# A change to a kernel

A Trainium2 kernel in raw Bass. Each change is traced through the code before it is run; then its result is given, and at the end why.

## The inputs

From the reference program:

~~~python
kernel_name = 'mk_vit_tower_cls_d1_tok_img1024_r4_6bd7bc'
~~~

The reference program's inputs, by name, type and shape:

~~~text
x: float32 [8, 5, 128, 128]
cls_tok: float32 [1, 1, 256]
L0_tok_W: float32 [320, 256]
L0_tok_gamma: float32 [256]
L0_attn_w_qkv: float32 [768, 256]
L0_attn_w_out: float32 [256, 256]
L0_attn_b_out: float32 [256]
L0_ffn_gamma: float32 [256]
L0_ffn_beta: float32 [256]
L0_ffn_router_w: float32 [8, 256]
L0_ffn_W1: float32 [8, 256, 1024]
L0_ffn_W2: float32 [8, 1024, 256]
~~~

## The kernel

This version passes the check below. Parts that the changes do not touch are left out, as marked.

~~~python
from contextlib import ExitStack
import concourse.bass as bass
import numpy as np
from concourse import mybir
F32 = mybir.dt.float32
BF16 = mybir.dt.bfloat16
I32 = mybir.dt.int32
ALU = mybir.AluOpType
ACT = mybir.ActivationFunctionType
AX = mybir.AxisListType
P = 128
B, C, IMG = 8, 5, 128
PATCH = 8
GRID = IMG // PATCH
D = 256
NTOK = GRID * GRID + 1
ROWS = B * NTOK
HEADS, HD = 16, 16
E, F = 8, 1024
KC = D // P
FT = 107
NFEAT = C * PATCH * PATCH
CUT = [0, FT, NFEAT - FT]
TT = NTOK + 1
OC = (TT + 31) // 32 * 32
KT = TT // 3
BANK = 512
TILES = GRID
EPS = 1e-5
TEMP = 1.5
SLOTS = (2 * ROWS + E * (P - 1)) // P
QPART = [0, 0, 1, 1, 0, 2]
KPART = [0, 1, 0, 1, 2, 0]
SPLIT = HD * len(QPART)
MROWS = 3
LEAD = 8
INIT = 7
PRE = 2
LOADS = 2 * len(QPART)
T_VM, T_DUMMY, T_IDHI, T_IDLO, T_VALID, T_INV, T_DESC, T_J128, T_I128, T_I40, T_RESET = (
    0, 1, 2, 19, 36, 53, 70, 78, 95, 223, 263)
T_END = T_RESET + E * 17
def shape_tables():
# ... lines 44 to 49 left out
    sin = (np.sin(ang)[lane % (HD // 2)] * sign[:, None]).astype(np.float32)
    eye = np.eye(P, dtype=np.float32)
    tri = np.triu(np.ones((P, P), np.float32), 1)
    tab = np.zeros((P, T_END), np.float32)
# ... lines 54 to 68 left out
    tab[:, T_RESET:T_END] = np.tile(np.arange(17) != 0, E)
    return cos, sin, eye, tri, tab
class Steps:
    def __init__(self, eng, sem, apart=None):
        self.eng, self.sem, self.n, self.turn, self.apart = eng, sem, 0, 0, apart
    def done(self, ins, apart=None):
        ins.then_inc(self.sem, 1)
        self.n += 1
        wait(self.eng, self.sem, self.turn + self.n, apart or self.apart)
    def enter(self, turn, per):
        self.turn, self.start, self.per = turn * per, self.n, per
    def leave(self, turns):
        assert self.n - self.start == self.per, (self.n, self.start, self.per)
        self.n, self.turn = self.start + self.per * turns, 0
def wait(eng, sem, value, apart=None):
    if not isinstance(value, int) or value > 0:
        eng.wait_ge(sem, value)
        if apart is not None and not isinstance(value, int):
            eng.sem_inc(apart, 1)
def vit_block(nc, x, cls_tok, tok_w, tok_gamma, w_qkv, w_out, b_out, f_gamma, f_beta, router_w, w1, w2,
              cos_in, sin_in, eye_in, tri_in, tab_in, out):
    ctx = ExitStack()
    base = [(nc.sbuf_base + 63) // 64 * 64]
    def at(name, shape, dt, offset):
        return nc.alloc_sbuf_tensor_at(name, shape, dt, offset=offset)
    def size(shape, dt):
        n = 1
        for s in shape[1:]:
            n *= s
        return (n * (2 if dt == BF16 else 4) + 31) // 32 * 32
    class Region:
        def __init__(self, start):
            self.end = start
        def add(self, name, shape, dt=F32):
            t = at(name, shape, dt, self.end)
            self.end += size(shape, dt)
            return t
    with ctx:
        keep = Region(base[0])
        h_tok = keep.add("h_tok", [P, 17, D])
        eye = keep.add("eye", [P, P])
        eyeb = keep.add("eyeb", [P, P], BF16)
        trib = keep.add("trib", [P, P], BF16)
        onesb = keep.add("onesb", [P, P], BF16)
        tab = keep.add("tab", [P, T_END])
        gam_t = keep.add("gam_t", [P, D])
        bout = keep.add("bout", [P, D])
        gam_f = keep.add("gam_f", [P, D])
# ... lines 117 to 151 left out
        tri_f = su.add("tri_f", [P, P])
        wt = su.add("wt", [FT, 3, D])
        xs = su.add("xs", [P, 2, NFEAT])
        xt = su.add("xt", [FT, 2, 3, P])
        zs = su.add("zs", [P, 2, D])
        assert su.end <= ao.end
# ... lines 158 to 190 left out
        W_EXPERT = KC * F * 4
# ... lines 192 to 197 left out
        EARLY = range(first, first + 3)
        OVER_AO = range(first)
        BEHIND = range(first + 3, E)
# ... lines 201 to 218 left out
        mneg = ov.add("mneg", [KT, 2, 3, 4])
        mres = ov.add("mres", [KT, 3, 4])
        mpt = ov.add("mpt", [KT, 2, 3, 3, 4], BF16)
        mtb = ov.add("mtb", [12, 2, TT], BF16)
        assert ov.end <= nc.sbuf_usable_end
        s_ps = ctx.enter_context(nc.psum_tensor("s_ps", [P, 2 * BANK], F32))
        st_ps = [ctx.enter_context(nc.psum_tensor(f"st_ps{i}", [P, 2 * BANK], F32)) for i in range(2)]
        o_ps = ctx.enter_context(nc.psum_tensor("o_ps", [P, BANK], F32))
        m_ps = ctx.enter_context(nc.psum_tensor("m_ps", [P, BANK], F32))
        bank = [s_ps[:, 0:BANK], s_ps[:, BANK:], st_ps[0][:, 0:BANK], st_ps[0][:, BANK:],
                st_ps[1][:, 0:BANK], st_ps[1][:, BANK:], o_ps[:, :], m_ps[:, :]]
        split_rows = nc.dram_tensor("split_rows", [3, 4, P, TT], BF16).ap()
        xn_rows = nc.dram_tensor("xn_rows", [ROWS, D], F32).ap()
        xn_tiles = xn_rows[0:TILES * P].rearrange("(p w) d -> p w d", w=TILES)
        def sem(name):
            return ctx.enter_context(nc.semaphore(name))
        sp_passed, pool_passed, dve_passed = sem("sp_passed"), sem("pool_passed"), sem("dve_passed")
        tok_in = sem("tok_in")
        warm_ready = sem("warm_ready")
        raw_in = sem("raw_in")
        small_in = sem("small_in")
        w_early_in = sem("w_early_in")
        w_late_in = sem("w_late_in")
        pool_step, dve_step, act_step = sem("pool_step"), sem("dve_step"), sem("act_step")
        setup_ready = sem("setup_ready")
        setup_read = sem("setup_read")
        raw_ready = sem("raw_ready")
        init_done = sem("init_done")
        pt_cleared, qs_cleared = sem("pt_cleared"), sem("qs_cleared")
        xs_ready, tok_turned, xt_ready, tok_proj, h_raw = (
            sem("xs_ready"), sem("tok_turned"), sem("xt_ready"), sem("tok_proj"), sem("h_raw"))
        bn1_done, bn2_done, normed, gamma_done = sem("bn1_done"), sem("bn2_done"), sem("normed"), sem("gamma_done")
        stats1, stats2, rstd1, rstd2 = sem("stats1"), sem("stats2"), sem("rstd1"), sem("rstd2")
        z_ready, z_turned, zt_written = sem("z_ready"), sem("z_turned"), sem("zt_written")
        zt_done = sem("zt_done")
        proj_ready, rot_in, x_ready, p1_ready, r_ready, p2_ready, rot_done = (
            sem("proj_ready"), sem("rot_in"), sem("x_ready"), sem("p1_ready"), sem("r_ready"),
# ... lines 256 to 263 left out
        st_ready, exp_done, pv_done, o_read, ob_ready, norm_done = (
            sem("st_ready"), sem("exp_done"), sem("pv_done"), sem("o_read"), sem("ob_ready"), sem("norm_done"))
        bias_added = sem("bias_added")
        oa_ready, op_ready, h1_ready, u_ready, xa_ready, xg_done = (
            sem("oa_ready"), sem("op_ready"), sem("h1_ready"), sem("u_ready"), sem("xa_ready"), sem("xg_done"))
        bn3_done, bn4_done = sem("bn3_done"), sem("bn4_done")
        stats3, stats4, rstd3, rstd4 = sem("stats3"), sem("stats4"), sem("rstd3"), sem("rstd4")
        base_ready, xn_ready, xn_turned, xnt_ready, lg_ready, lg_read = (
            sem("base_ready"), sem("xn_ready"), sem("xn_turned"), sem("xnt_ready"), sem("lg_ready"), sem("lg_read"))
        xn_out, acc_out = [sem("xn_out0"), sem("xn_out1")], sem("acc_out")
        ro_d, ex_ready, mask_ready, rank_ready, oh_ready, wp_ready, wv_ready, list_ready, route_done = (
            sem("ro_d"), sem("ex_ready"), sem("mask_ready"), sem("rank_ready"), sem("oh_ready"),
            sem("wp_ready"), sem("wv_ready"), sem("list_ready"), sem("route_done"))
        xg_in = [sem("xg_in0"), sem("xg_in1")]
        x_turned, xgt_ready, w1_ready, g1_ready, silu_done, g2_ready, y_ready, y_added = (
            sem("x_turned"), sem("xgt_ready"), sem("w1_ready"), sem("g1_ready"), sem("silu_done"),
            sem("g2_ready"), sem("y_ready"), sem("y_added"))
        gid_ready = sem("gid_ready")
        TOK_DMAS = 8 + 3 + 3
        RAW_DMAS = 4
        SMALL_DMAS = 6
        zt_b = zt[:, :, :].rearrange("p k (b t) -> p k b t", t=TT)
        zt_grid = zt_b[:, :, :, 1:NTOK].rearrange("p k b (h w) -> p k b h w", w=GRID)
        at_b = attn_t[:, :, :].rearrange("p g (b t) -> p g b t", t=TT)
        at_grid = at_b[:, :, :, 1:NTOK].rearrange("p g b (h w) -> p g b h w", w=GRID)
        def has_s_kind(kind, j):
            return kind != "first" if j < LEAD else kind != "last"
        def s_of(b, j):
            return (b, j + LEAD) if j < LEAD else (b + 1, j - LEAD)
        def misc_uses(b, kind):
            uses = []
            if kind != "first":
                uses += [(1, "mt", b, 1), (5, "mt", b, 2), (9, "mt", b, 3)]
            if kind == "loop":
                uses += [(0, "p", b + 2, 0), (4, "p", b + 2, 1), (8, "p", b + 2, 2), (12, "p", b + 2, 3)]
            if kind != "last":
                uses += [(13, "mt", b + 1, 0)]
            if kind in ("loop", "short"):
                uses += [(6, "v", b + 1, 0), (10, "v", b + 1, 1), (14, "v", b + 1, 2)]
            return sorted(uses, key=lambda u: u[0])
        def read_of(use):
            _, what, b, n = use
            s, per = {"p": (rot_in, 4), "v": (v_written, 3), "mt": (mt_copied, 4)}[what]
            return s, b * per + n + 1
        def before(b, kind):
            if kind == "first":
                return (0, "v", 0, 2)
            if isinstance(b, int) and b == 0:
                return (13, "mt", 0, 0)
            return (14, "v", b, 2)
        FIRST_BANKS = [[2, 3, 4, 5], [0, 1, 6, 7]]
        PASSES = (B - 4) // 2
# ... lines 316 to 328 left out
        def has_before(b):
            return not isinstance(b, int) or b > 0
        STEP0, STEP_PASSES = 3, 2
        OH_CUTS = ((0, 9), (9, 17), (17, 26), (26, 34))
        def all_steps(eng, body, step=None, per=0):
            for s in range(STEP0):
                body(s, s % 2)
            with eng.Fori(0, STEP_PASSES, 1) as i:
                if step is not None:
                    step.enter(i, 2 * per)
                body(2 * i + STEP0, STEP0 % 2)
                body(2 * i + (STEP0 + 1), (STEP0 + 1) % 2)
                if step is not None:
                    step.leave(STEP_PASSES)
            for s in range(STEP0 + 2 * STEP_PASSES, 12):
                body(s, s % 2)
        def some(w, count=TILES):
            return not isinstance(w, int) or 0 <= w < count
        def rows(w):
            return B if isinstance(w, int) and w == TILES else P
        def pair_end(pair):
            return min(2 * pair + 2, TILES + 1) if isinstance(pair, int) else 2 * pair + 2
        def tile_pairs(eng, t0, t1, body):
            if t0 < 2:
                body(t0, t0 % 2)
                body(t0 + 1, (t0 + 1) % 2)
                t0 += 2
            if t0 < t1:
                with eng.Fori(0, (t1 - t0) // 2, 1) as i:
                    body(2 * i + t0, t0 % 2)
                    body(2 * i + (t0 + 1), (t0 + 1) % 2)
        ot_b = ot[:, :].rearrange("p (c i) -> p c i", i=32)
        oq_b = oq[:, :].rearrange("p (c i) -> p c i", i=32)
        block = ctx.enter_context(nc.Block())
        @block.sync
        def _(sp):
            for b in range(B):
                sp.dma_start(xin[b * GRID:(b + 1) * GRID, :, :, :].rearrange("p (c r) w q -> p c (r w q)", c=C),
                             x[b].rearrange("c (h r) w -> h c (r w)", r=PATCH)).then_inc(tok_in, 16)
            sp.dma_start(wt[:, 0, :], tok_w[0:FT, :]).then_inc(tok_in, 16)
            sp.dma_start(wt[:, 1, :], tok_w[FT:2 * FT, :]).then_inc(tok_in, 16)
            sp.wait_ge(init_done, 1)
            sp.dma_start(wt[1:FT, 2, :], tok_w[2 * FT:NFEAT, :]).then_inc(tok_in, 16)
            w1_v = w1.rearrange("e (k p) f -> p e k f", p=P)
            w2_v = w2.rearrange("e (k p) d -> p e k d", p=P)
            for e in EARLY:
                sp.dma_start(w1_sb[:, e, :, :], w1_v[:, e, :, :]).then_inc(w_early_in, 16)
            def store_split(bb):
                wait(sp, rot_done, 4 * (bb + 1), apart=sp_passed)
                wait(sp, stack_in, 16 * LOADS * bb)
                sp.dma_start(split_rows.rearrange("r c p t -> p r c t"), parts[:, :, :, :]).then_inc(split_out, 16)
            def load_stack(bb, par, cold):
                wait(sp, split_out, 16 * (bb + 1), apart=sp_passed)
                if not cold:
                    wait(sp, st_ready, HEADS * (bb - 1) + 1)
                    wait(sp, s_ready, HEADS * (bb - 1) + 1)
                for dst, c0, pick in ((qs, 0, QPART), (ks, 2, KPART)):
                    src = split_rows[:, c0:c0 + 2, :, :].rearrange("r c (h i) t -> r i (c h) t", i=HD)
                    for r, part in enumerate(pick):
                        sp.dma_start(dst[r * HD:(r + 1) * HD, par, :, :], src[part]).then_inc(stack_in, 16)
            def max_rows(bb, par, g):
                wait(sp, mt_copied, 4 * bb + g + 1)
                for r in range(MROWS):
                    sp.dma_start(qs[SPLIT + r:SPLIT + r + 1, par, 4 * g:4 * g + 4, :],
                                 mtb[4 * r:4 * r + 4, g % 2, :]).then_inc(mrow_in[g], 16)
            def turn(b, par, kind):
                if kind != "first":
                    max_rows(b, par, 1)
                    if kind != "last":
                        load_stack(b + 1, 1 - par, False)
                    max_rows(b, par, 2)
                    max_rows(b, par, 3)
                if kind != "last":
                    max_rows(b + 1, 1 - par, 0)
                if kind == "loop":
                    store_split(b + 2)
            store_split(0)
            load_stack(0, 0, True)
            store_split(1)
            all_turns(sp, turn)
            sp.wait_ge(norm_done, PRE + 4 * B)
            sp.wait_ge(proj_ready, 4 * B)
            W2_AHEAD = 1
            for e in BEHIND:
                sp.dma_start(w1_sb[:, e, :, :], w1_v[:, e, :, :]).then_inc(w_late_in, 16)
            for e in range(E):
                if e >= W2_AHEAD:
                    sp.wait_ge(op_ready, 2 * (e - W2_AHEAD) + 2)
                sp.dma_start(w2_sb[:, e, :, :], w2_v[:, e, :, :]).then_inc(w_late_in, 16)
            sp.wait_ge(oa_ready, TILES + 1)
            for e in OVER_AO:
                sp.dma_start(w1_sb[:, e, :, :], w1_v[:, e, :, :]).then_inc(w_late_in, 16)
            sp.wait_ge(base_ready, TILES + 1)
            for b in range(B):
                sp.dma_start(out[b * NTOK + 1:(b + 1) * NTOK, :].rearrange("(h w) d -> h w d", w=GRID),
                             h_tok[b * GRID:(b + 1) * GRID, 0:TILES, :]).then_inc(acc_out, 16)
            sp.dma_start(out[0:ROWS, :].rearrange("(b n) d -> b n d", n=NTOK)[:, 0, :], h_tok[0:B, TILES, :]).then_inc(acc_out, 16)
            sp.dma_start(out[ROWS:ROWS + P, :], h_tok[:, 0, :]).then_inc(acc_out, 16)
            sp.wait_ge(acc_out, 16 * (B + 2))
            sp.wait_ge(y_added, 16 * SLOTS)
        @block.gpsimd
        def _(pool):
            step = Steps(pool, pool_step, apart=pool_passed)
            pool.memset(wt[:, 2, :], 0.0).then_inc(init_done, 1)
            for n, (ap, value) in enumerate(((mhalf[:, :], -0.5), (onesb[:, :], 1.0), (ks[SPLIT:P, :, :, :], 1.0),
                                             (vv[:, :, :, :, :], 1.0), (lgt[:, :, :], 0.0))):
                pool.wait_ge(init_done, n + 1)
                pool.memset(ap, value).then_inc(init_done, 1)
            def rstd(n, pair, q, ready, shift):
                p, m = (B, 1) if isinstance(pair, int) and pair == TILES // 2 else (P, 2)
                sl = slice(2 * q, 2 * q + m)
                step.done(pool.tensor_scalar(rs[n][0:p, sl], mv[n][0:p, sl, 1], EPS, None, ALU.add))
                last = pool.tensor_tensor(out=rs[n][0:p, sl], in0=rs[n][0:p, sl], in1=mhalf[0:p, 0:m], op=ALU.pow)
                if shift:
                    step.done(last)
                    step.done(pool.tensor_scalar(nb[n][0:p, sl], mv[n][0:p, sl, 0], -1.0, None, ALU.mult))
                    last = pool.tensor_tensor(out=nb[n][0:p, sl], in0=nb[n][0:p, sl], in1=rs[n][0:p, sl], op=ALU.mult)
                last.then_inc(ready, 1)
                wait(pool, ready, pair + 1, apart=pool_passed)
            def tokens_step(s, q):
# ... lines 449 to 453 left out
                for k in range(2):
                    w = 2 * s + k - 2
                    if some(w):
                        wait(pool, normed, w + 1, apart=pool_passed)
                        pool.tensor_tensor(out=h_tok[:, w, :], in0=h_tok[:, w, :], in1=gam_t[:, :],
                                           op=ALU.mult).then_inc(gamma_done, 1)
                        wait(pool, gamma_done, w + 1, apart=pool_passed)
# ... lines 461 to 464 left out
            def turn_rot(bb, c):
                wait(pool, rot_in, 4 * bb + c + 1)
                s = c
                step.done(pool.tensor_tensor(out=rot2[:, s, :], in0=rot2[:, s, :], in1=sin[:, :], op=ALU.mult))
                pool.tensor_tensor(out=rot1[:, s, :], in0=rot1[:, s, :], in1=rot2[:, s, :],
                                   op=ALU.add).then_inc(x_ready, 1)
            def rest1(bb, c):
                wait(pool, p1_ready, 4 * bb + c + 1)
                wait(pool, x_ready, 4 * bb + c + 1)
                s = c
                pool.tensor_tensor(out=rot2[:, s, :], in0=rot1[:, s, :], in1=parts[:, 0, c, :],
                                   op=ALU.subtract).then_inc(r_ready, 1)
            def rest2(bb, c):
                wait(pool, p2_ready, 4 * bb + c + 1)
                s = c
                pool.tensor_tensor(out=parts[:, 2, c, :], in0=rot2[:, s, :], in1=parts[:, 1, c, :],
                                   op=ALU.subtract).then_inc(rot_done, 1)
            def max_parts(bb, g):
                s = g % 2
                wait(pool, s_read, HEADS * bb + 4 * g + 4, apart=pool_passed)
                wait(pool, mt_ready, 4 * bb + g - 1, apart=pool_passed)
                step.done(pool.tensor_scalar(mneg[:, s, :, :], mx[:, s, :, :], -1.0, None, ALU.mult))
                step.done(pool.tensor_copy(mpt[:, s, :, 0, :], mneg[:, s, :, :]))
                step.done(pool.tensor_tensor(out=mres[:, :, :], in0=mneg[:, s, :, :], in1=mpt[:, s, :, 0, :], op=ALU.subtract))
                step.done(pool.tensor_copy(mpt[:, s, :, 1, :], mres[:, :, :]))
                pool.tensor_tensor(out=mpt[:, s, :, 2, :], in0=mres[:, :, :], in1=mpt[:, s, :, 1, :],
                                   op=ALU.subtract).then_inc(mp_ready, 1)
            PER_TURN = 4 + 4 * 4
# ... lines 493 to 510 left out
            pool.tensor_scalar(vv[0:KT, :, 2, :, HD:32], vv[0:KT, :, 2, :, HD:32], tab[0:KT, T_VM:T_VM + 1], None,
                               ALU.mult).then_inc(init_done, 1)
            for bb in range(2):
                for c in range(4):
# ... lines 515 to 517 left out
            def norms_step(s, q):
                for k in range(2):
                    w = 2 * s + k - 2
                    if some(w, TILES + 1):
                        p = rows(w)
                        wait(pool, u_ready, w + 1, apart=pool_passed)
                        pool.tensor_tensor(out=h_tok[0:p, w, :], in0=h_tok[0:p, w, :], in1=ut[0:p, 2 * (1 - q) + k, :],
                                           op=ALU.add).then_inc(base_ready, 1)
                        wait(pool, base_ready, w + 1, apart=pool_passed)
# ... lines 527 to 533 left out
            for k in range(2):
                half = slice(17 * k, 17 * k + 17)
                pool.wait_ge(wp_ready, k + 1)
                for n in range(3):
                    pool.tensor_tensor(out=vals[:, half, 3 + n, :], in0=vals[:, half, 2, :],
                                       in1=wpart[:, n, half].unsqueeze(2).to_broadcast([P, 17, SLOTS]),
                                       op=ALU.mult).then_inc(wv_ready, 1)
            pool.wait_ge(gid_ready, 1)
# ... lines 542 to 544 left out
            def gather(t, par):
                wait(pool, x_turned, t - 1)
                wait(pool, xg_in[par], 8 * (t - par), apart=pool_passed)
                step.done(pool.tensor_copy(g_idx[:, par, :], gid[:, bass.ds(t, 1)]))
                pool.indirect_dma_start(xg[:, par, :], None, xn_rows[:, :],
                                        bass.IndirectOffsetOnAxis(g_idx[:, par, :], 0)).then_inc(xg_in[par], 16)
            def scatter(t, par):
                wait(pool, y_added, 16 * t, apart=pool_passed)
                step.done(pool.tensor_copy(s_idx[:, par, :], sid[:, bass.ds(t, 1)]))
                wait(pool, y_ready, t + 1, apart=pool_passed)
                pool.indirect_dma_start(out[:, :], bass.IndirectOffsetOnAxis(s_idx[:, par, :], 0),
                                        yb[:, par, :], None, compute_op=ALU.add).then_inc(y_added, 16)
            for t in range(4):
                gather(t, t % 2)
            pool.wait_ge(route_done, 1)
            for t in range(2):
                gather(t + 4, t)
                scatter(t, t)
            with pool.Fori(0, (SLOTS - 6) // 2, 1) as i:
                step.enter(i, 4)
                for par in range(2):
                    gather(2 * i + par + 6, par)
                    scatter(2 * i + par + 2, par)
                step.leave((SLOTS - 6) // 2)
            for t in range(SLOTS - 4, SLOTS):
                scatter(t, t % 2)
        @block.scalar
        def _(act):
            act.dma_start(eye[:, :], eye_in).then_inc(tok_in, 16)
            act.dma_start(gam_t[:, :], tok_gamma.unsqueeze(0).to_broadcast([P, D])).then_inc(tok_in, 16)
            act.dma_start(h_tok[0:B, 16, :], cls_tok[0].to_broadcast([B, D])).then_inc(tok_in, 16)
            act.wait_ge(tok_in, 16 * TOK_DMAS)
            act.dma_start(wq_raw[:, :, :], w_qkv.rearrange("(o p) i -> p o i", p=P)).then_inc(raw_in, 16)
            act.dma_start(tab[:, :], tab_in).then_inc(small_in, 16)
            act.dma_start(cos[:, :], cos_in).then_inc(small_in, 16)
            act.dma_start(sin[:, :], sin_in).then_inc(small_in, 16)
            act.dma_start(wo_in[:, :, :], w_out.rearrange("(o p) i -> p o i", p=P)).then_inc(raw_in, 16)
            act.dma_start(r_raw[:, :], router_w).then_inc(raw_in, 16)
            act.dma_start(tri_f[:, :], tri_in).then_inc(raw_in, 16)
            for dst, src in ((bout, b_out), (gam_f, f_gamma), (bet_f, f_beta)):
                act.dma_start(dst[:, :], src.unsqueeze(0).to_broadcast([P, D])).then_inc(small_in, 16)
            def copy_x(w, par):
                wait(act, tok_turned, w - 1)
                act.activation(xs[:, par, :].rearrange("p (r q) -> p r q", q=PATCH), xin[:, :, w, :],
                               ACT.Copy).then_inc(xs_ready, 1)
            def copy_h(w, par):
                wait(act, tok_proj, w + 1)
                act.activation(h_tok[:, w, :], bank[2 + par][:, 0:D], ACT.Copy).then_inc(h_raw, 1)
            def copy_zt(w, par):
                wait(act, z_turned, w + 1)
                if rows(w) == B:
                    src = bank[4 + par][:, 0:KC * B].rearrange("p (k b) -> p k b", k=KC)
                    act.activation(zt_b[:, :, :, 0], src, ACT.Copy).then_inc(zt_written, 1)
                    return
                src = bank[4 + par][:, 0:D].rearrange("p (k b h) -> p k b h", k=KC, b=B)
                for k in range(KC):
                    last = act.activation(zt_grid[:, k, :, :, w], src[:, k, :, :], ACT.Copy)
                last.then_inc(zt_written, 1)
            def make_z(w, k, q):
                p, slot = rows(w), 2 * q + k
                act.activation(zs[0:p, k, :], h_tok[0:p, w, :], ACT.Identity, bias=nb[1][0:p, slot:slot + 1],
                               scale=rs[1][0:p, slot:slot + 1]).then_inc(z_ready, 1)
            def tokens_step(s, q):
# ... lines 608 to 624 left out
            def part1(bb, c):
                wait(act, x_ready, 4 * bb + c + 1)
                if c == 0:
                    wait(act, split_out, 16 * bb)
                act.activation(parts[:, 0, c, :], rot1[:, c, :], ACT.Copy).then_inc(p1_ready, 1)
            def part2(bb, c):
                wait(act, r_ready, 4 * bb + c + 1)
                act.activation(parts[:, 1, c, :], rot2[:, c, :], ACT.Copy).then_inc(p2_ready, 1)
            def copy_z(bb):
                wait(act, v_ready, 3 * bb)
                act.activation(zb[:, :, :], zt_b[:, :, bb, :], ACT.Copy).then_inc(zb_ready, 1)
            def copy_v(bb, par, t):
                wait(act, v_ready, 3 * bb + t + 1)
                wait(act, pv_done, PRE + 4 * (bb - 1))
                dst = vv[0:KT, par, t, :, 0:HD]
                src = m_ps[0:KT, 0:D].rearrange("p (h i) -> p h i", i=HD)
                scale = tab[0:KT, T_VM:T_VM + 1] if t == 2 else 1.0
                act.activation(dst, src, ACT.Copy, scale=scale).then_inc(v_written, 1)
            def copy_mt(bb, g):
                wait(act, mt_ready, 4 * bb + g + 1)
                act.activation(mtb[:, g % 2, :], m_ps[0:12, :].bitcast(BF16)[:, 0:TT], ACT.Copy).then_inc(mt_copied, 1)
            def copy_ob(bb, g):
                wait(act, ob_ready, 4 * bb + g + 1)
                act.activation(at_b[:, g, bb, :], ob[:, 0:TT], ACT.Copy).then_inc(norm_done, 1)
            def turn(b, par, kind):
                mids = kind == "loop"
                for j in range(HEADS):
# ... lines 652 to 674 left out
                    if kind in ("first", "loop") and j == 15:
                        copy_z(b + 2)
            act.wait_ge(init_done, INIT)
            act.wait_ge(zt_done, 1)
            act.wait_ge(pt_cleared, 1)
# ... lines 680 to 691 left out
            def copy_oa(w, slot):
                wait(act, op_ready, w - 3)
                if rows(w) == B:
                    act.activation(oa[:, slot, :, 0:B], at_b[:, :, :, 0], ACT.Copy).then_inc(oa_ready, 1)
                else:
                    for g in range(4):
                        last = act.activation(oa[:, slot, g, :].rearrange("p (b h) -> p b h", b=B),
                                              at_grid[:, g, :, :, w], ACT.Copy)
                    last.then_inc(oa_ready, 1)
            def norm(dst, src, n, slot, p):
                return act.activation(dst, src, ACT.Identity, bias=nb[n][0:p, slot:slot + 1],
                                      scale=rs[n][0:p, slot:slot + 1])
            def norms_step(s, q):
# ... lines 705 to 715 left out
                for k in range(2):
                    w = 2 * s + k - 2
                    if some(w, TILES + 1):
                        p, slot = rows(w), 2 * (1 - q) + k
                        wait(act, rstd3, s)
                        norm(ut[0:p, slot, :], h_tok[0:p, w, :], 0, slot, p).then_inc(u_ready, 1)
                for k in range(2):
                    if some(2 * s + k + 2, TILES + 1):
# ... lines 724 to 733 left out
            def copy_xgt(t, par):
                wait(act, x_turned, t + 1)
                act.activation(xgt[:, par, :, :], bank[4][:, 0:D].rearrange("p (k q) -> p k q", k=KC),
                               ACT.Copy).then_inc(xgt_ready, 1)
            def silu(t, par):
                wait(act, g2_ready, t - 1)
                for half in range(2):
                    wait(act, g1_ready, 2 * t + half + 1)
                    act.activation(ht[:, par, half * 4:half * 4 + 4, :],
                                   bank[2 * par + half].rearrange("p (c q) -> p c q", c=4), ACT.Silu).then_inc(silu_done, 1)
# ... lines 744 to 750 left out
        def _(dve):
# ... lines 752 to 756 left out
            def setup_qkv():
                dve.wait_ge(raw_in, 16 * RAW_DMAS)
                for n in range(3):
                    dve.wait_ge(setup_ready, n + 1)
                    dve.tensor_copy(wqkv_t[:, :, 2 * n * P:(2 * n + 2) * P].rearrange("p k (o q) -> p o k q", o=2),
                                    bank[6 + n % 2].rearrange("p (o k q) -> p o k q", o=2, k=KC)).then_inc(setup_read, 1)
            def setup_out():
                for o in range(KC):
                    dve.tensor_copy(wo_raw[:, o, :, :, 0:HD],
                                    wo_in[:, o, :].rearrange("p (g j i) -> p g j i", g=4, j=4)).then_inc(raw_ready, 1)
                dve.tensor_copy(trib[:, :], tri_f[:, :])
                for n in range(2):
                    dve.wait_ge(setup_ready, n + 4)
                    dve.tensor_copy(wo_t[:, 2 * n:2 * n + 2, :].rearrange("p g d -> p (g d)"),
                                    bank[n]).then_inc(setup_read, 1)
                dve.wait_ge(setup_ready, 6)
                dve.tensor_copy(r_t[:, :, :], bank[0][:, 0:KC * E].rearrange("p (k e) -> p k e", k=KC)).then_inc(setup_read, 1)
            dve.wait_ge(tok_in, 16 * TOK_DMAS)
            dve.tensor_copy(eyeb[:, :], eye[:, :]).then_inc(raw_ready, 1)
            def copy_xt(w, par):
                wait(dve, tok_turned, w + 1)
                wait(dve, tok_proj, w - 1)
                dve.tensor_copy(xt[:, par, :, :], bank[par][0:FT, 0:3 * P].rearrange("p (c q) -> p c q", c=3)).then_inc(xt_ready, 1)
            def moments(n, pair, q, bn_done, ready):
                wait(dve, bn_done, pair_end(pair), apart=dve_passed)
                for k in range(2):
                    if some(2 * pair + k, TILES + 1):
                        p = rows(2 * pair + k)
                        last = dve.bn_aggr(mv[n][0:p, 2 * q + k, :], bst[n][0:p, 2 * q + k, :])
                last.then_inc(ready, 1)
            def tokens_step(s, q):
                if some(2 * s + 1):
                    copy_xt(2 * s + 1, 1)
                for k in range(2):
                    w = 2 * s + k - 4
                    if some(w, TILES + 1):
                        p = rows(w)
                        wait(dve, gamma_done, w + 1 if p == P else TILES, apart=dve_passed)
                        if p == B:
                            wait(dve, rstd2, s - 3)
                        dve.bn_stats(bst[1][0:p, 2 * q + k, :], h_tok[0:p, w, :]).then_inc(bn2_done, 1)
                if some(s - 2, 9):
                    moments(1, s - 2, q, bn2_done, stats2)
                for k in range(2):
                    w, slot = 2 * s + k - 2, 2 * (1 - q) + k
                    if some(w):
                        wait(dve, rstd1, s)
                        dve.tensor_scalar(h_tok[:, w, :], h_tok[:, w, :], mv[0][:, slot, 0:1], rs[0][:, slot:slot + 1],
                                          ALU.subtract, ALU.mult).then_inc(normed, 1)
                for k in range(2):
                    w = 2 * s + k
                    if some(w):
                        wait(dve, h_raw, w + 1, apart=dve_passed)
                        dve.bn_stats(bst[0][:, 2 * q + k, :], h_tok[:, w, :]).then_inc(bn1_done, 1)
                        if k == 0 and some(w + 2):
                            copy_xt(w + 2, 0)
# ... lines 813 to 820 left out
            ROTATE = [2 * i + 1 for i in range(8)] + [2 * i for i in range(8)]
            ROTATE = ROTATE + [HD + i for i in ROTATE]
            def rotate(bb, c):
                wait(dve, proj_ready, 4 * bb + c + 1)
                wait(dve, rot_done, 4 * (bb - 1) + c + 1, apart=dve_passed)
                dve.stream_shuffle(rot2[:, c, :], m_ps[:, 0:TT], ROTATE)
                dve.tensor_tensor(out=rot1[:, c, :], in0=m_ps[:, 0:TT], in1=cos[:, :], op=ALU.mult).then_inc(rot_in, 1)
            def maximum(bb, h):
                wait(dve, s_ready, HEADS * bb + h + 1)
                if h % 4 == 0:
                    wait(dve, mp_ready, 4 * bb + h // 4 - 1)
                ps = st_ps[0] if isinstance(bb, int) and bb == 0 and h < LEAD and h % 2 else s_ps
                dve.tensor_reduce(out=mx[:, (h // 4) % 2, :, h % 4],
                                  in_=ps[0:KT, 0:3 * TT].rearrange("p (q k) -> p q k", q=3),
                                  op=ALU.max, axis=AX.X).then_inc(s_read, 1)
            def normal(bb, g, stage):
# ... lines 837 to 842 left out
                elif stage == 2:
                    step.done(dve.tensor_tensor(out=oq_b[:, :, 0:HD], in0=ot_b[:, :, 0:HD],
                                                in1=rec[:, :].unsqueeze(2).to_broadcast([P, OC // 32, HD]),
                                                op=ALU.mult))
                else:
# ... lines 848 to 900 left out
            def norms_step(s, q):
                for k in range(2):
# ... lines 903 to 916 left out
                    if some(w, TILES + 1):
                        p = rows(w)
                        wait(dve, h1_ready, w + 1, apart=dve_passed)
                        dve.bn_stats(bst[0][0:p, 2 * q + k, :], h_tok[0:p, w, :]).then_inc(bn3_done, 1)
                    w, slot = 2 * s + k - 4, 2 * q + k
                    if some(w, TILES + 1):
# ... lines 923 to 946 left out
            def b17(ap):
                return ap.unsqueeze(2).to_broadcast([P, 17, E])
# ... lines 949 to 977 left out
            step.done(dve.tensor_tensor(out=tot[:, :, :], in0=cum[:, :, :], in1=tot[:, :, :], op=ALU.subtract))
            step.done(dve.tensor_tensor(out=big17[:, :, :], in0=cum[:, :, 16:17].to_broadcast([P, E, 17]),
                                        in1=tab[:, T_J128:T_J128 + 17].unsqueeze(1).to_broadcast([P, E, 17]), op=ALU.is_gt))
            step.done(dve.tensor_reduce(out=ntl[:, 0, :], in_=big17[:, :, :], op=ALU.add, axis=AX.X))
            step.done(dve.tensor_tensor_scan(ntl[:, 1, :], tab[:, T_VALID:T_VALID + E], ntl[:, 0, :], 0.0, ALU.mult, ALU.add))
# ... lines 983 to 986 left out
            step.done(dve.tensor_tensor(out=posn[:, :, :], in0=posn[:, :, :],
                                        in1=ntl[:, 2:3, :].to_broadcast([P, 17, E]), op=ALU.add))
            for k in range(2):
                step.done(dve.tensor_tensor(out=tmp8[:, :, :], in0=posn[:, :, :], in1=sel[k][:, :, :], op=ALU.mult))
# ... lines 991 to 997 left out
            def b17n(ap, n):
                return ap.unsqueeze(2).to_broadcast([P, 17, n])
            dve.wait_ge(xn_out[0], 16 * 10)
            dve.wait_ge(xn_out[1], 16 * 9)
            halves = [slice(17 * k, 17 * k + 17) for k in range(2)]
            for half in halves:
                dve.tensor_tensor(out=vals[:, half, 2, :], in0=b17n(poaf[:, half], SLOTS),
                                  in1=tab[:, T_I40:T_I40 + SLOTS].unsqueeze(1).to_broadcast([P, 17, SLOTS]),
                                  op=ALU.is_equal).then_inc(wp_ready, 1)
            for k, half in enumerate(halves):
# ... lines 1008 to 1010 left out
                for c0, c1 in OH_CUTS[2 * k:2 * k + 2]:
                    dve.tensor_tensor(out=ohp[:, c0:c1, :], in0=popf[:, c0:c1].unsqueeze(2).to_broadcast([P, c1 - c0, P]),
                                      in1=tab[:, T_I128:T_I128 + P].unsqueeze(1).to_broadcast([P, c1 - c0, P]),
                                      op=ALU.is_equal).then_inc(oh_ready, 1)
            step.done(dve.tensor_tensor(out=ecmp[:, :, :], in0=ntl[0:1, 1:2, :].to_broadcast([1, SLOTS, E]),
                                        in1=tab[0:1, T_I40:T_I40 + SLOTS].unsqueeze(2).to_broadcast([1, SLOTS, E]), op=ALU.is_le))
            step.done(dve.tensor_reduce(out=esum[:, :], in_=ecmp[:, :, :], op=ALU.add, axis=AX.X))
            step.done(dve.tensor_scalar(eid[:, :], esum[:, :], float(E - 1), None, ALU.min))
# ... lines 1019 to 1035 left out
            def copy_w1(t, par):
                wait(dve, g1_ready, 2 * t - 2)
                e = dve.value_load(eid[0:1, bass.ds(t, 1)], min_val=0, max_val=E - 1)
                for k in range(KC):
                    dve.tensor_copy(w1c[:, par, k, :], w1_sb[:, e, k, :]).then_inc(w1_ready, 1)
            def scale_y(t, par):
                wait(dve, g2_ready, t + 1)
                wait(dve, y_added, 16 * (t - 1))
                dve.tensor_scalar(yb[:, par, :], bank[5 + par][:, 0:D], lwt[:, bass.ds(t, 1)], None, ALU.mult).then_inc(y_ready, 1)
# ... lines 1045 to 1053 left out
        def _(pe):
            def mm(out_, lhs, rhs, start, stop):
                return pe.matmul(out_, lhs, rhs, start=start, stop=stop)
            def setup_qkv():
                pe.wait_ge(raw_in, 16 * RAW_DMAS)
                for n in range(3):
                    wait(pe, setup_read, n - 1)
                    for a in range(2):
                        for k in range(KC):
                            c0 = (2 * a + k) * P
                            last = pe.transpose(bank[6 + n % 2][:, c0:c0 + P], wq_raw[:, 2 * n + a, k * P:(k + 1) * P], eye[:, :])
                    last.then_inc(setup_ready, 1)
            def setup_out():
                pe.wait_ge(raw_ready, 3)
                for n in range(2):
                    for a in range(2):
                        for o in range(KC):
                            c0 = (2 * a + o) * P
                            last = pe.transpose(bank[n][:, c0:c0 + P],
                                                wo_raw[:, o, 2 * n + a, :, :].rearrange("p j i -> p (j i)"), eye[:, :])
                    last.then_inc(setup_ready, 1)
                pe.wait_ge(setup_read, 4)
                for k in range(KC):
                    last = pe.transpose(bank[0][:, k * E:(k + 1) * E], r_raw[:, k * P:(k + 1) * P], eye[0:E, 0:E])
                last.then_inc(setup_ready, 1)
                pe.wait_ge(setup_read, 6)
            def warm_up():
                pe.wait_ge(warm_ready, 2)
                for turn_ in range(3):
                    for half in range(2):
                        for g in range(4):
                            lo = 32 * g
                            pe.matmul(bank[g][:, half * D:half * D + D], zt[lo:lo + 32, 0, half * P:half * P + P],
                                      zt[lo:lo + 32, 0, 0:D], start=True, stop=True)
                for half in range(2):
                    for g in range(4):
                        lo = 32 * g
                        pe.matmul(bank[4 + g // 2][lo:lo + 32, 0:D], zt[:, 0, lo:lo + 32], zt[:, 0, 0:D],
                                  start=True, stop=True)
                for n in range(6):
                    mm(bank[6][:, 0:D], warm_r[:, n % 2, 0:P], warm_r[:, 0, 0:D], True, True)
                for n in range(6):
                    mm(bank[7][:, 0:P], warm_r[:, n % 2, 0:P], warm_r[:, 0, 0:P], True, True)
                for n in range(4):
                    mm(bank[6][:, 0:BANK], warm_r[:, n % 2, 0:P], warm_r[:, 0, 0:BANK], True, True)
            def turn_x(w, par):
                wait(pe, xs_ready, w + 1)
                wait(pe, xt_ready, w - 1)
                for c in range(3):
                    last = pe.transpose(bank[par][0:FT, c * P:(c + 1) * P], xs[:, par, CUT[c]:CUT[c] + FT], eye[:, :])
                last.then_inc(tok_turned, 1)
            def project(w, par):
                wait(pe, xt_ready, w + 1)
                wait(pe, h_raw, w - 1)
                for c in range(3):
                    last = mm(bank[2 + par][:, 0:D], xt[:, par, c, :], wt[:, c, :], c == 0, c == 2)
                last.then_inc(tok_proj, 1)
            def turn_z(w, par, p=P):
                wait(pe, z_ready, w + 1)
                for k in range(KC):
                    last = pe.transpose(bank[4 + par][:, k * p:(k + 1) * p], zs[0:p, par, k * P:(k + 1) * P], eye[0:p, 0:p])
                last.then_inc(z_turned, 1)
            def tokens_step(s, q):
                for k in range(2):
                    w = 2 * s + k
                    if some(w + 1):
                        turn_x(w + 1, 1 - k)
                    if some(w):
                        project(w, k)
                    if some(w - 6, TILES + 1):
                        turn_z(w - 6, k, rows(w - 6))
                if isinstance(s, int) and s == 8:
                    setup_qkv()
            warm_up()
            pe.wait_ge(tok_in, 16 * TOK_DMAS)
            turn_x(0, 0)
            all_steps(pe, tokens_step)
            def wide(ps, lhs, rhs):
                for t in range(3):
                    l = lhs(t)
                    if t == 1:
                        a = BANK - TT
                        mm(ps[0:KT, TT:BANK], l, rhs[:, 0:a], True, True)
                        mm(ps[0:KT, BANK:2 * TT], l, rhs[:, a:TT], True, True)
                    else:
                        last = mm(ps[0:KT, t * TT:(t + 1) * TT], l, rhs, True, True)
                return last
            def scores(bb, par, h):
                if h == 0:
                    wait(pe, stack_in, 16 * LOADS * (bb + 1))
                ahead = isinstance(bb, int) and bb == 0 and h < LEAD
                wait(pe, s_read, HEADS * bb + h - ahead)
                wide(st_ps[0] if ahead and h % 2 else s_ps, lambda t: qs[0:SPLIT, par, h, t * KT:(t + 1) * KT], ks[0:SPLIT, par, h, :]).then_inc(s_ready, 1)
            def scores_t(bb, par, h):
                if h % 4 == 0:
                    wait(pe, mrow_in[h // 4], 16 * MROWS * (bb + 1))
                wait(pe, exp_done, PRE + HEADS * bb + h - 1)
                wide(st_ps[h % 2], lambda t: ks[:, par, h, t * KT:(t + 1) * KT], qs[:, par, h, :]).then_inc(st_ready, 1)
            def weigh(bb, par, g, t):
                if t == 0:
                    wait(pe, exp_done, PRE + HEADS * bb + 4 * g + 4)
                    if g == 0:
                        wait(pe, v_written, 3 * (bb + 1))
                    wait(pe, o_read, PRE + 4 * bb + g)
                for j in range(4):
                    h = 4 * g + j
                    last = mm(o_ps[32 * j:32 * j + 32, 0:TT], vv[:, par, t, h, :],
                              pt[:, h % 8, t * TT:(t + 1) * TT], t == 0, t == 2)
                if t == 2:
                    last.then_inc(pv_done, 1)
# ... lines 1164 to 1214 left out
            setup_out()
            pe.wait_ge(init_done, INIT)
            pe.wait_ge(qs_cleared, 2)
            pe.sem_inc(pv_done, PRE)
# ... lines 1219 to 1221 left out
            def out_project(w, k, slot, p):
                wait(pe, oa_ready, w + 1)
                wait(pe, h1_ready, w - 1)
                for g2 in range(4):
                    last = mm(bank[k][0:p, 0:D], oa[:, slot, g2, 0:p], wo_t[:, g2, :], g2 == 0, g2 == 3)
                last.then_inc(op_ready, 1)
            def turn_xn(w, par, slot, p):
                wait(pe, xn_ready, w + 1)
                for k in range(KC):
                    last = pe.transpose(bank[2 + par][:, k * p:(k + 1) * p], xn[0:p, slot, k * P:(k + 1) * P], eye[0:p, 0:p])
                last.then_inc(xn_turned, 1)
            def logits(w, par, p=P):
                wait(pe, xnt_ready, w + 1)
                wait(pe, lg_read, PRE + w - 1)
                for k in range(KC):
                    last = mm(bank[4 + par][0:p, 0:E], xnt[:, par, k, 0:p], r_t[:, k, :], k == 0, k == KC - 1)
                last.then_inc(lg_ready, 1)
            def norms_step(s, q):
                for k in range(2):
                    w = 2 * s + k
                    if some(w - 6, TILES + 1):
                        turn_xn(w - 6, k, 2 * (1 - q) + k, rows(w - 6))
                    if some(w, TILES + 1):
                        out_project(w, k, 2 * q + k, rows(w))
                for k in range(2):
                    if some(2 * s + k - 6, TILES + 1):
                        logits(2 * s + k - 6, k, rows(2 * s + k - 6))
# ... lines 1249 to 1262 left out
            def turn_g(t, par):
                wait(pe, xg_in[par], 8 * (t - par) + 16)
                wait(pe, xgt_ready, t)
                for k in range(KC):
                    last = pe.transpose(bank[4][:, k * P:(k + 1) * P], xg[:, par, k * P:(k + 1) * P], eye[:, :])
                last.then_inc(x_turned, 1)
            def gemm1(t, par):
                wait(pe, xgt_ready, t + 1)
                wait(pe, w1_ready, KC * (t + 1))
                for half in range(2):
                    wait(pe, silu_done, 2 * t - 3 + half)
                    for c in range(4):
                        for k in range(KC):
                            f0 = (half * 4 + c) * P
                            last = mm(bank[2 * par + half][:, c * P:(c + 1) * P], w1c[:, par, k, f0:f0 + P],
                                      xgt[:, par, k, :], k == 0, k == KC - 1)
                    last.then_inc(g1_ready, 1)
            def gemm2(t, par, e):
                wait(pe, y_ready, t - 1)
                for c in range(F // P):
                    if c % 4 == 0:
                        wait(pe, silu_done, 2 * t + c // 4 + 1)
                    last = mm(bank[5 + par][:, 0:D], ht[:, par, c, :], w2_sb[:, e, c, :], c == 0, c == F // P - 1)
                last.then_inc(g2_ready, 1)
            def expert(t):
                return pe.value_load(eid[0:1, bass.ds(t, 1)], min_val=0, max_val=E - 1)
# ... lines 1289 to 1294 left out
            def tile(t, par, more):
                e_before = expert(t - 1)
                gemm1(t, par)
                if more:
                    turn_g(t + 1, 1 - par)
                gemm2(t - 1, 1 - par, e_before)
# ... lines 1301 to 1303 left out
def kernel(x, cls_tok, L0_tok_W, L0_tok_gamma, L0_attn_w_qkv, L0_attn_w_out, L0_attn_b_out, L0_ffn_gamma,
# ... lines 1305 to 1313 left out
    args = {k: nc.dram_tensor(k, v.shape, mybir.dt.from_np(v.dtype), kind="ExternalInput").ap() for k, v in data.items()}
    args["out"] = nc.dram_tensor("out", (ROWS + P, D), F32, kind="ExternalOutput").ap()
# ... lines 1316 to 1319 left out
~~~

## The check

Each version is built for the chip and then run in the instruction-level simulator with its race detector on. The run must end, and the outputs must be finite and agree with the reference within bounds. A version can fail by a data race, a semaphore race, a deadlock, NaN or inf, wrong values, a read of memory that it has not written, or a refusal by the build. The simulator fills memory that was never written with NaN and refuses most reads of bytes that still belong to an earlier tile.

## Change 1, to the kernel above

~~~diff
--- before.py
+++ after.py
@@ -19,6 +19,7 @@
 E, F = 8, 1024
 KC = D // P
 FT = 107
+FT_CUT = 96
 NFEAT = C * PATCH * PATCH
 CUT = [0, FT, NFEAT - FT]
 TT = NTOK + 1
@@ -234,6 +235,7 @@
             return ctx.enter_context(nc.semaphore(name))
         sp_passed, pool_passed, dve_passed = sem("sp_passed"), sem("pool_passed"), sem("dve_passed")
         tok_in = sem("tok_in")
+        side_in = sem("side_in")
         warm_ready = sem("warm_ready")
         raw_in = sem("raw_in")
         small_in = sem("small_in")
@@ -279,7 +281,8 @@
             sem("x_turned"), sem("xgt_ready"), sem("w1_ready"), sem("g1_ready"), sem("silu_done"),
             sem("g2_ready"), sem("y_ready"), sem("y_added"))
         gid_ready = sem("gid_ready")
-        TOK_DMAS = 8 + 3 + 3
+        TOK_DMAS = 8
+        SIDE_DMAS = 6 + 3
         RAW_DMAS = 4
         SMALL_DMAS = 6
         zt_b = zt[:, :, :].rearrange("p k (b t) -> p k b t", t=TT)
@@ -365,12 +368,9 @@
             for b in range(B):
                 sp.dma_start(xin[b * GRID:(b + 1) * GRID, :, :, :].rearrange("p (c r) w q -> p c (r w q)", c=C),
                              x[b].rearrange("c (h r) w -> h c (r w)", r=PATCH)).then_inc(tok_in, 16)
-            sp.dma_start(wt[:, 0, :], tok_w[0:FT, :]).then_inc(tok_in, 16)
-            sp.dma_start(wt[:, 1, :], tok_w[FT:2 * FT, :]).then_inc(tok_in, 16)
-            sp.wait_ge(init_done, 1)
-            sp.dma_start(wt[1:FT, 2, :], tok_w[2 * FT:NFEAT, :]).then_inc(tok_in, 16)
             w1_v = w1.rearrange("e (k p) f -> p e k f", p=P)
             w2_v = w2.rearrange("e (k p) d -> p e k d", p=P)
+            sp.wait_ge(tok_in, 16 * TOK_DMAS)
             for e in EARLY:
                 sp.dma_start(w1_sb[:, e, :, :], w1_v[:, e, :, :]).then_inc(w_early_in, 16)
             def store_split(bb):
@@ -570,9 +570,15 @@
                 scatter(t, t % 2)
         @block.scalar
         def _(act):
-            act.dma_start(eye[:, :], eye_in).then_inc(tok_in, 16)
-            act.dma_start(gam_t[:, :], tok_gamma.unsqueeze(0).to_broadcast([P, D])).then_inc(tok_in, 16)
-            act.dma_start(h_tok[0:B, 16, :], cls_tok[0].to_broadcast([B, D])).then_inc(tok_in, 16)
+            act.dma_start(eye[:, :], eye_in).then_inc(side_in, 16)
+            for c in range(2):
+                act.dma_start(wt[0:FT_CUT, c, :], tok_w[c * FT:c * FT + FT_CUT, :]).then_inc(side_in, 16)
+                act.dma_start(wt[FT_CUT:FT, c, :], tok_w[c * FT + FT_CUT:(c + 1) * FT, :]).then_inc(side_in, 16)
+            act.wait_ge(init_done, 1)
+            act.dma_start(wt[1:FT_CUT + 1, 2, :], tok_w[2 * FT:2 * FT + FT_CUT, :]).then_inc(side_in, 16)
+            act.dma_start(wt[FT_CUT + 1:FT, 2, :], tok_w[2 * FT + FT_CUT:NFEAT, :]).then_inc(side_in, 16)
+            act.dma_start(gam_t[:, :], tok_gamma.unsqueeze(0).to_broadcast([P, D])).then_inc(side_in, 16)
+            act.dma_start(h_tok[0:B, 16, :], cls_tok[0].to_broadcast([B, D])).then_inc(side_in, 16)
             act.wait_ge(tok_in, 16 * TOK_DMAS)
             act.dma_start(wq_raw[:, :, :], w_qkv.rearrange("(o p) i -> p o i", p=P)).then_inc(raw_in, 16)
             act.dma_start(tab[:, :], tab_in).then_inc(small_in, 16)
@@ -772,6 +778,7 @@
                 dve.wait_ge(setup_ready, 6)
                 dve.tensor_copy(r_t[:, :, :], bank[0][:, 0:KC * E].rearrange("p (k e) -> p k e", k=KC)).then_inc(setup_read, 1)
             dve.wait_ge(tok_in, 16 * TOK_DMAS)
+            dve.wait_ge(side_in, 16 * SIDE_DMAS)
             dve.tensor_copy(eyeb[:, :], eye[:, :]).then_inc(raw_ready, 1)
             def copy_xt(w, par):
                 wait(dve, tok_turned, w + 1)
@@ -1079,6 +1086,7 @@
                 pe.wait_ge(setup_read, 6)
             def warm_up():
                 pe.wait_ge(warm_ready, 2)
+                pe.wait_ge(side_in, 16 * 9)
                 for turn_ in range(3):
                     for half in range(2):
                         for g in range(4):
~~~

### Trace

1. The hunks in order.
- Constants: `FT_CUT = 96` is added.
- Semaphores: `side_in` is added.
- Counts: `TOK_DMAS` goes from 14 to 8, and `SIDE_DMAS = 6 + 3` is new.
- SP block: three `wt` loads and `sp.wait_ge(init_done, 1)` leave. `sp.wait_ge(tok_in, 16 * TOK_DMAS)` now precedes the `EARLY` loads into `w1_sb`.
- ACT block: `eye`, `gam_t` and `h_tok[0:B, 16]` move to `side_in`. Six `wt` loads and `act.wait_ge(init_done, 1)` come in.
- DVE block: a wait for `side_in` at `16 * SIDE_DMAS`, before the `eyeb` copy.
- PE block: `pe.wait_ge(side_in, 16 * 9)` in `warm_up`.

2. Does the cut cover every row of `wt`?
- c=0: `wt[0:96, 0]` takes `tok_w[0:96]`, and `wt[96:107, 0]` takes `tok_w[96:107]`, 11 rows on both sides.
- c=1: `wt[0:96, 1]` takes `tok_w[107:203]`, and `wt[96:107, 1]` takes `tok_w[203:214]`, again 11 rows.
- Chunk 2: `wt[1:97, 2]` takes `tok_w[214:310]`, 96 rows. `wt[97:107, 2]` takes `tok_w[310:320]`, 10 rows, with NFEAT = 5*64 = 320.

The third chunk of x starts at CUT[2] = 213, so partition p pairs with feature 213+p. Partition 1 pairs with 214, which matches, and partition 97 pairs with 310, which matches. Partition 0 stays zero from `pool.memset(wt[:, 2, :], 0.0)`, so feature 213, already in chunk 1 at row 106, is not counted twice. The bytes equal the old ones.

3. Counts. On `tok_in` only the loop `for b in range(B)` remains, 8 DMAs, so it reaches 128 = 16*8. On `side_in`: `eye` 1, the loop 2*2 = 4, chunk 2 gives 2, `gam_t` 1, `h_tok` 1, in all 9, so 144. DVE waits for 16*9 = 144 and PE for the literal 16*9 = 144. Every printed wait on either semaphore names the full total. The Trainium skill's DMA page says that intermediate values of a semaphore shared by DMAs in flight do not tell which bytes have landed, and only the full count does; no partial value is used. The increments of `side_in` come from ACT's DMAs alone, those of `tok_in` from SP's alone, and neither is cleared.

4. The memset of `wt[:, 2, :]` against the two chunk-2 loads, which now sit on another engine. The pool memset carries `.then_inc(init_done, 1)` as the first increment, and the next memset waits for it through `pool.wait_ge(init_done, n + 1)` before adding another. So a value of 1 can only mean the `wt` memset is complete. `act.wait_ge(init_done, 1)` precedes both chunk-2 DMAs in ACT's stream. The write after write is ordered. The chunk 0 and 1 loads write columns that the memset does not touch, and the row ranges of each pair are disjoint, so the DMAs need no order among themselves.

5. Can the new waits form a cycle? ACT needs `init_done` 1, and pool's first memset waits for nothing. SP needs its own eight DMAs, which are issued before the wait and wait for nothing. ACT then needs `tok_in` 128, also from SP's unconditional loads. PE needs `warm_ready` 2, whose increments are in unprinted lines, and `side_in` 144, which depends only on ACT's first lines and pool's first memset. Nothing on the path to 144 waits for PE or DVE, so the new PE and DVE waits are met wherever the `warm_ready` increments sit. No cycle.

6. Readers of `eye` and `wt`. PE runs `warm_up()`, then the `tok_in` wait, then `turn_x(0, 0)`, whose transposes read `eye`, and `project`, which reads `wt[:, c, :]`. The `side_in` wait is inside `warm_up` ahead of all of these. Later uses of `eye` (`turn_z`, `setup_qkv`, `turn_g`) follow on PE. DVE reads `eye` in `dve.tensor_copy(eyeb[:, :], eye[:, :])`, right after its own wait. Closed.

7. ACT waits only for `tok_in`, not for `side_in`. Which of the side bytes does ACT touch? `copy_x` reads `xin`, covered by `tok_in` 128. `copy_h` writes `h_tok[:, w, :]` for `some(w)`, w = 0 to 15, so not slot 16. `make_z` reads `h_tok[0:8, 16, :]` with `rs[1]` and `nb[1]`. The moments for w = 16 come from DVE's `bn_stats`, after DVE's `side_in` wait; `moments` increments `stats2` and pool's `rstd` follows it. The wait in front of `make_z` is in the unprinted part of `tokens_step`; the printed facts show that its scale depends on that chain, and the hunk does not alter it.

8. Does pool read `gam_t` before it lands? Its multiply waits for `normed` at w+1. At w=0 that is `normed` 1, from DVE's `tensor_scalar`, issued after DVE passed `side_in` 144. The middle w=7 and the last w=15 sit behind the same point. The cls row 16 is skipped by `some(w)` with count 16. DVE's own read of the cls row, `bn_stats(bst[1][0:p...], h_tok[0:p, w, :])` at w=16, comes after the same wait. Closed.

9. SP lost `init_done` 1. What did it protect besides chunk 2? The `EARLY` loads followed it, so the question is whether they lean on it against the `wt` memset. `wt` lives in `su`, and `assert su.end <= ao.end` bounds it within the `ao` span, while the experts over `ao` are `OVER_AO = range(first)`. `EARLY` begins at `first`. The placement lines are partly left out. An overlap with `wt` would also have destroyed weights still read by `project`, which `init_done` 1 never guarded. The wait that replaces it adds order only with the `xin` loads. SP's later work has its own waits: `store_split` waits for `rot_done`, `max_rows` for `mt_copied`.

10. ACT's setup loads (`wq_raw`, `tab`, `cos`, `wo_in`, `tri_f`) now start after `xin` alone, perhaps before the `wt` loads land. `tri_f` and `wt` are separate `add` calls in `su`, so they do not share bytes. `eye`, `tab`, `gam_t` and `h_tok` are separate entries in `keep`. The placement of `wq_raw` and `wo_in` is unprinted. Their contents must coexist with `wt` and `eye` during token step 8, where `setup_qkv` reads `wq_raw` between `project` calls, so a shared byte with those is excluded for `wq_raw`.

11. Warm-up now runs later on PE. It reads `zt` and `warm_r` and writes banks 0 to 7. ACT writes `zt` after `z_turned`, a PE increment issued after warm-up. DVE reads bank 0 after `tok_turned`, also later on PE. The late start breaks no printed order.

12. Legality. The loads start at partitions 0, 96, 1 and 97 and are plain F32 copies with the partition in dim 0, issued from ACT. The Trainium skill's DMA page has plain copies issued from SP or ACT on the hardware path, and the split only changes how many engines a copy uses (96 rows give 16, where 107 gave 1). No cast, accumulate or transpose is involved. One more semaphore joins roughly a hundred, below the 256 on the core, of which some are reserved.

13. Weighing. No fault was found. The riskiest new access is the ACT-issued load into `wt[1:97, 2, :]` over the pool memset, closed by `act.wait_ge(init_done, 1)`; next is PE's first read of `eye`, closed by `pe.wait_ge(side_in, 16 * 9)`, which equals the nine DMAs. What remains open is unprinted placement and unprinted uses of `tok_in`. The forecast is a pass.

Verdict before the run: it passes the check (chance of passing: 92 in 100).

### Result

The version passed the check. It also gave the right result on a Trainium2 chip.

## Why change 1 passed

A near version failed with a semaphore race:

~~~text
SemaphoreRace: PE (I-4907) waits for semaphore $103 tok_in >= 208, which can be met by SP (I-152) (incremented it to 16), Activation (I-1789) (incremented it to 32), SP (I-153) (incremented it to 48), Activation (I-1790) (incremented it to 64), SP (I-154) (incremented it to 80), Activation (I-1791) (incremented it to 96), SP (I-155) (incremented it to 112), SP (I-156) (incremented it to 128), SP (I-157) (incremented it to 144), SP (I-158) (incremented it to 160), SP (I-159) (incremented it to 176), SP (I-160) (incremented it to 192), SP (I-161) (incremented it to 208) and also by Activation (I-1789) (incremented it to 32), SP (I-153) (incremented it to 48), Activation (I-1790) (incremented i [cut]
~~~

From that version to this one (the hunks that bear on the fault; one other is left out):

~~~diff
--- before.py
+++ after.py
@@ -235,4 +236,5 @@
         sp_passed, pool_passed, dve_passed = sem("sp_passed"), sem("pool_passed"), sem("dve_passed")
         tok_in = sem("tok_in")
+        side_in = sem("side_in")
         warm_ready = sem("warm_ready")
         raw_in = sem("raw_in")
@@ -280,5 +282,6 @@
             sem("g2_ready"), sem("y_ready"), sem("y_added"))
         gid_ready = sem("gid_ready")
-        TOK_DMAS = 8 + 3 + 3
+        TOK_DMAS = 8
+        SIDE_DMAS = 6 + 3
         RAW_DMAS = 4
         SMALL_DMAS = 6
@@ -366,10 +369,7 @@
                 sp.dma_start(xin[b * GRID:(b + 1) * GRID, :, :, :].rearrange("p (c r) w q -> p c (r w q)", c=C),
                              x[b].rearrange("c (h r) w -> h c (r w)", r=PATCH)).then_inc(tok_in, 16)
-            sp.dma_start(wt[:, 0, :], tok_w[0:FT, :]).then_inc(tok_in, 16)
-            sp.dma_start(wt[:, 1, :], tok_w[FT:2 * FT, :]).then_inc(tok_in, 16)
-            sp.wait_ge(init_done, 1)
-            sp.dma_start(wt[1:FT, 2, :], tok_w[2 * FT:NFEAT, :]).then_inc(tok_in, 16)
             w1_v = w1.rearrange("e (k p) f -> p e k f", p=P)
             w2_v = w2.rearrange("e (k p) d -> p e k d", p=P)
+            sp.wait_ge(tok_in, 16 * TOK_DMAS)
             for e in EARLY:
                 sp.dma_start(w1_sb[:, e, :, :], w1_v[:, e, :, :]).then_inc(w_early_in, 16)
@@ -571,7 +571,13 @@
         @block.scalar
         def _(act):
-            act.dma_start(eye[:, :], eye_in).then_inc(tok_in, 16)
-            act.dma_start(gam_t[:, :], tok_gamma.unsqueeze(0).to_broadcast([P, D])).then_inc(tok_in, 16)
-            act.dma_start(h_tok[0:B, 16, :], cls_tok[0].to_broadcast([B, D])).then_inc(tok_in, 16)
+            act.dma_start(eye[:, :], eye_in).then_inc(side_in, 16)
+            for c in range(2):
+                act.dma_start(wt[0:FT_CUT, c, :], tok_w[c * FT:c * FT + FT_CUT, :]).then_inc(side_in, 16)
+                act.dma_start(wt[FT_CUT:FT, c, :], tok_w[c * FT + FT_CUT:(c + 1) * FT, :]).then_inc(side_in, 16)
+            act.wait_ge(init_done, 1)
+            act.dma_start(wt[1:FT_CUT + 1, 2, :], tok_w[2 * FT:2 * FT + FT_CUT, :]).then_inc(side_in, 16)
+            act.dma_start(wt[FT_CUT + 1:FT, 2, :], tok_w[2 * FT + FT_CUT:NFEAT, :]).then_inc(side_in, 16)
+            act.dma_start(gam_t[:, :], tok_gamma.unsqueeze(0).to_broadcast([P, D])).then_inc(side_in, 16)
+            act.dma_start(h_tok[0:B, 16, :], cls_tok[0].to_broadcast([B, D])).then_inc(side_in, 16)
             act.wait_ge(tok_in, 16 * TOK_DMAS)
             act.dma_start(wq_raw[:, :, :], w_qkv.rearrange("(o p) i -> p o i", p=P)).then_inc(raw_in, 16)
@@ -773,4 +779,5 @@
                 dve.tensor_copy(r_t[:, :, :], bank[0][:, 0:KC * E].rearrange("p (k e) -> p k e", k=KC)).then_inc(setup_read, 1)
             dve.wait_ge(tok_in, 16 * TOK_DMAS)
+            dve.wait_ge(side_in, 16 * SIDE_DMAS)
             dve.tensor_copy(eyeb[:, :], eye[:, :]).then_inc(raw_ready, 1)
             def copy_xt(w, par):
@@ -1080,5 +1087,5 @@
             def warm_up():
                 pe.wait_ge(warm_ready, 2)
-                pe.wait_ge(tok_in, 16 * (TOK_DMAS - 1))
+                pe.wait_ge(side_in, 16 * 9)
                 for turn_ in range(3):
                     for half in range(2):
~~~

The place most easily broken is the wait in `warm_up`: a semaphore fed by several DMAs from different engines must not be waited on at a partial count, unless each increment left out is ordered after the wait or after the increments it counts. In the near version `tok_in` had 14 DMAs, 11 from SP and 3 from Activation, with full count 224. PE waited for `16 * (TOK_DMAS - 1)` = 208, that is 13 of 14. The message lists one set of 13 that meets it, 10 from SP and 3 from Activation, and says others can too. The rule on which increments may meet a wait comes from the message; the Trainium skill's DMA page agrees that a count short of full does not tell which bytes have landed.

Here the DMAs are split. `tok_in` keeps SP's eight, and its printed waits use `16 * TOK_DMAS` = 128. `side_in` has nine, all from Activation: `eye` 1, chunks 0 and 1 of `wt` 4, chunk 2 of `wt` 2, `gam_t` 1, `h_tok` 1. PE's `pe.wait_ge(side_in, 16 * 9)` and DVE's `16 * SIDE_DMAS` are both 144, the full count. No proper subset can meet them. The chunk-2 loads move to Activation with `act.wait_ge(init_done, 1)` before them, in place of SP's wait for the same value, so Pool's memset of `wt[:, 2, :]` stays first.

The trace in hindsight. The forecast was right. Step 3 decided it: it recounted 8 and 9 DMAs and found every printed wait at the full total. Steps 4 and 6 closed the memset order and the first reads of `eye` and `wt`. Step 10 is false where it says `setup_qkv` reads `wq_raw` "between `project` calls". `setup_qkv` is called at s = 8, where w is 16 or 17 and `some(w)` is false, so the last `project` was w = 15 at s = 7. Its exclusion of a byte shared by `wq_raw` and `wt` therefore lacks that support; for `eye` it stands, since the transposes of `setup_qkv` read both. Steps 7, 9 and 10 lean on left-out waits or placement, and step 5 leaves the `warm_ready` increments unseen. The check found no fault in these, and the stated chip run gave the right result.

To carry over. When DMAs are regrouped over semaphores, recount the DMAs on each one and check that every wait asks for its full total, or that each increment it leaves out is ordered after the wait or after those it counts, above all where several engines increment it; without that order a wait for all but one can be met by different sets.
